# Reordering of the query transpose, its evacuation and the probability transposes that share a PSUM bank, in a hand-synchronised gated cross-attention plus top-2 MoE kernel

A Trainium2 kernel in raw Bass, reviewed for correctness before it was run.

## The reference

~~~python
import numpy as np
import jax
import jax.numpy as jnp
def _softmax(x, axis=-1):
    return jax.nn.softmax(x, axis=axis)
def _gelu(x):
    return jax.nn.gelu(x, approximate=True)
def _silu(x):
    return jax.nn.silu(x)
def _sigmoid(x):
    return jax.nn.sigmoid(x)
def _layernorm(x, axis=-1, eps=1e-05):
    m = jnp.mean(x, axis=axis, keepdims=True)
    v = jnp.var(x, axis=axis, keepdims=True)
    return (x - m) / jnp.sqrt(v + eps)
def _scatter_add(tgt, idx, src, axis=0):
    return tgt.at[idx].add(src)
def _segment_sum(src, seg, n):
    return jax.ops.segment_sum(src, seg, n)
kernel_name = 'mk_flamingo_gated_d1_seqx_r8_f60df6'
def setup_inputs(seed: int=0):
    np.random.seed(seed)
    _w = jnp.asarray
    def _rec_inputs():
        import jax
        import jax.numpy as jnp
        _rk = jax.random.key(seed)
        x = -0.0003929 + 0.9999 * jax.random.normal(jax.random.fold_in(_rk, 1), (16, 100, 128), jnp.float32)
        _lenS = 100 - jax.random.randint(jax.random.fold_in(_rk, 7), (16,), 0, max(1, 100 // 4) + 1, jnp.int32)
        _lenS2 = 1444 - jax.random.randint(jax.random.fold_in(_rk, 8), (16,), 0, max(1, 1444 // 4) + 1, jnp.int32)
        _ctx_1024P = jax.random.normal(jax.random.fold_in(_rk, 11), (16, 16, 128), jnp.float32)
        _ctx_1024c = jax.random.dirichlet(jax.random.fold_in(_rk, 511), 0.3 * jnp.ones((16,), jnp.float32), (16, 1444))
        _ctx_1024t = jnp.einsum('bsk,bkd->bsd', _ctx_1024c, _ctx_1024P)
        _ctx_1024t = _ctx_1024t * jax.lax.rsqrt(jnp.mean(jnp.square(_ctx_1024t)) + 1e-12) * 0.953939
        ctx_1024 = 2.81802e-05 + 1.00001 * (_ctx_1024t + 0.3 * jax.random.normal(jax.random.fold_in(_rk, 611), (16, 1444, 128), jnp.float32))
        _validS = jnp.arange(100)[None, :] < _lenS[:, None]
        _validS2 = jnp.arange(1444)[None, :] < _lenS2[:, None]
        _causal = jnp.tril(jnp.ones((100, 100), dtype=bool))
        mask_BxS2_fk0 = jnp.where(jnp.broadcast_to(_validS2[:, :], (16, 1444)), 0.0, 1.0).astype(jnp.float32)
        _g = jax.random.normal(jax.random.fold_in(_rk, 9001), (2, 1), jnp.float32)
        _g = jnp.sign(_g) * jnp.maximum(jnp.abs(_g), 1.0) + (_g == 0) * 1.0
        g_xattn = _g[0]
        g_ffn = _g[1]
        return (x, ctx_1024, mask_BxS2_fk0, g_xattn, g_ffn)
    x, ctx_1024, mask_BxS2_fk0, g_xattn, g_ffn = _rec_inputs()
    def _L0_xattn_setup():
        import jax, jax.numpy as jnp
        import numpy as np
        B, LQ, LK, D = (8, 256, 256, 128)
        key = jax.random.key(seed)
        k1, k2, k3, k4, k5 = jax.random.split(key, 5)
        inp = jax.random.normal(k1, (B, LQ, D), dtype=jnp.float32)
        memory = jax.random.normal(k2, (B, LK, D), dtype=jnp.float32)
        mask = (jax.random.uniform(k3, (B, LK)) < 0.15).astype(jnp.float32)
        w_input = jax.random.uniform(k4, (1, D), dtype=jnp.float32, minval=-1.0 / np.sqrt(D), maxval=1.0 / np.sqrt(D))
        dot_scale = jax.random.uniform(k5, (D,), dtype=jnp.float32, minval=0.0, maxval=1.0 / np.sqrt(D))
        return {'input': inp, 'memory': memory, 'mask': mask, 'w_input': w_input, 'dot_scale': dot_scale}
    _L0_xattn_all = _L0_xattn_setup()
    _L0_xattn_in = {k: v for k, v in _L0_xattn_all.items() if k in ('w_input', 'dot_scale')}
    del _L0_xattn_all
    def _L0_ffn_setup():
        import jax, jax.numpy as jnp
        import numpy as np
        B, S, D, F, E, TOPK = (4, 256, 128, 512, 8, 2)
        def _moe_forward(x, W_router, W_gate, W_up, W_down):
            logits = jnp.einsum('bsd,ed->bse', x, W_router)
            probs = jax.nn.softmax(logits, axis=-1)
            gates, indices = jax.lax.top_k(probs, TOPK)
            gates = gates / jnp.sum(gates, axis=-1, keepdims=True)
            weights = jnp.sum(gates[..., None] * jax.nn.one_hot(indices, E, dtype=x.dtype), axis=-2)
            weights_e = jnp.moveaxis(weights, -1, 0)
            def body(acc, params):
                wg, wu, wd, wt = params
                gate = jax.nn.silu(jnp.einsum('bsd,fd->bsf', x, wg))
                up = jnp.einsum('bsd,fd->bsf', x, wu)
                y = jnp.einsum('bsf,df->bsd', gate * up, wd)
                return (acc + wt[..., None] * y, None)
            out, _ = jax.lax.scan(body, jnp.zeros_like(x), (W_gate, W_up, W_down, weights_e))
            return out
        key = jax.random.key(seed)
        k1, k2, k3, k4, k5 = jax.random.split(key, 5)
        x = jax.random.normal(k1, (B, S, D), dtype=jnp.float32)
        W_router = jax.random.normal(k2, (E, D), dtype=jnp.float32) / np.sqrt(D)
        W_gate = jax.random.normal(k3, (E, F, D), dtype=jnp.float32) / np.sqrt(D)
        W_up = jax.random.normal(k4, (E, F, D), dtype=jnp.float32) / np.sqrt(D)
        W_down = jax.random.normal(k5, (E, D, F), dtype=jnp.float32) / np.sqrt(F)
        return {'x': x, 'W_router': W_router, 'W_gate': W_gate, 'W_up': W_up, 'W_down': W_down}
    _L0_ffn_all = _L0_ffn_setup()
    _L0_ffn_in = {k: v for k, v in _L0_ffn_all.items() if k in ('W_router', 'W_gate', 'W_up', 'W_down')}
    del _L0_ffn_all
    return {'x': x, 'ctx_1024': ctx_1024, 'mask_BxS2_fk0': mask_BxS2_fk0, 'g_xattn': g_xattn, 'g_ffn': g_ffn, 'L0_xattn_w_input': _L0_xattn_in['w_input'], 'L0_xattn_dot_scale': _L0_xattn_in['dot_scale'], 'L0_ffn_W_router': _L0_ffn_in['W_router'], 'L0_ffn_W_gate': _L0_ffn_in['W_gate'], 'L0_ffn_W_up': _L0_ffn_in['W_up'], 'L0_ffn_W_down': _L0_ffn_in['W_down']}
def reference(x, ctx_1024, mask_BxS2_fk0, g_xattn, g_ffn, L0_xattn_w_input, L0_xattn_dot_scale, L0_ffn_W_router, L0_ffn_W_gate, L0_ffn_W_up, L0_ffn_W_down):
    import jax
    import jax.numpy as jnp
    def _L0_xattn_ref(input, memory, mask, w_input, dot_scale):
        import jax, jax.numpy as jnp
        import numpy as np
        B, LQ, LK, D = (8, 256, 256, 128)
        input_dot = jnp.einsum('bqd,od->bqo', input, w_input)
        cross_dot = jnp.einsum('bqd,bkd->bqk', input * dot_scale, memory)
        att = input_dot + cross_dot - 1e+30 * mask[:, None, :]
        weight_one = jax.nn.softmax(att, axis=-1)
        output_one = jnp.einsum('bqk,bkd->bqd', weight_one, memory)
        return output_one
    def _L0_ffn_ref(x, W_router, W_gate, W_up, W_down):
        import jax, jax.numpy as jnp
        import numpy as np
        B, S, D, F, E, TOPK = (4, 256, 128, 512, 8, 2)
        def _moe_forward(x, W_router, W_gate, W_up, W_down):
            logits = jnp.einsum('bsd,ed->bse', x, W_router)
            probs = jax.nn.softmax(logits, axis=-1)
            gates, indices = jax.lax.top_k(probs, TOPK)
            gates = gates / jnp.sum(gates, axis=-1, keepdims=True)
            weights = jnp.sum(gates[..., None] * jax.nn.one_hot(indices, E, dtype=x.dtype), axis=-2)
            weights_e = jnp.moveaxis(weights, -1, 0)
            def body(acc, params):
                wg, wu, wd, wt = params
                gate = jax.nn.silu(jnp.einsum('bsd,fd->bsf', x, wg))
                up = jnp.einsum('bsd,fd->bsf', x, wu)
                y = jnp.einsum('bsf,df->bsd', gate * up, wd)
                return (acc + wt[..., None] * y, None)
            out, _ = jax.lax.scan(body, jnp.zeros_like(x), (W_gate, W_up, W_down, weights_e))
            return out
        return _moe_forward(x, W_router, W_gate, W_up, W_down)
    x = x + jnp.tanh(g_xattn[0]) * _L0_xattn_ref(_layernorm(x, axis=-1), ctx_1024, mask_BxS2_fk0, L0_xattn_w_input, L0_xattn_dot_scale)
    x = x + jnp.tanh(g_ffn[0]) * _L0_ffn_ref(_layernorm(x, axis=-1), L0_ffn_W_router, L0_ffn_W_gate, L0_ffn_W_up, L0_ffn_W_down)
    return x
_drawn_inputs = setup_inputs
def setup_inputs(seed=0):
    import zlib
    import numpy as np
    out = dict(_drawn_inputs(seed))
    spreads = {}
    factors = {}
    for name, (base, spread) in spreads.items():
        noise = np.random.default_rng([zlib.crc32(name.encode()), seed]).standard_normal(out[name].shape)
        drawn = base * np.exp(spread * noise) if base else spread * noise
        out[name] = jnp.asarray(drawn.astype(out[name].dtype))
    for name, factor in factors.items():
        out[name] = (out[name] * factor).astype(out[name].dtype)
    return out
~~~

## The kernel before

This version failed with a data race:

~~~text
PsumBankConflict: PSUM bank conflict (core 0): Activation READ(psum) and the earlier PE WRITE(psum) both use PSUM bank 5, partitions 0-31, and nothing orders them: the earlier instruction is PE instruction #37 and engine Activation is only synchronized with PE instructions through #36. Two engines may not access one 2048-byte PSUM bank within the same 32-partition quadrant at the same time, reads included and whether or not their bytes overlap (here partitions 0-127 on PE and 0-120 on Activation): the bank is one single-ported RAM per partition and the hardware does not arbitrate. On trn2 the NEFF runs to completion and NRT reports TRAINIUM_NC_ERROR_TYPE_PSUM_COLLISION (NRT_EXEC_COMPLETED_WITH_ERR, code 1004), a colliding read can return corrupted data and a colliding Activation or DVE write is mostly dropped; measured for every pairing of a PE write, an Activation read or write and a DVE read or write in one block, clean across quadrants and across banks. Order the two with a semaphore wait, or put them on different banks. (neuron-cc's scheduler fences such pairs, in a pass concourse does not run; Tile serializes the accesses to each PSUM bank.)
Prior Instruction I-1221 :  PE Matmult wait:S[xn_done]>=3 out=[dt.float32@psum_set+2960:[[4096, 128], [1, 100]]] in=[dt.float32@identity_set:[[128, 100], [1, 100]], dt.float32@xn_set:[[256, 100], [1, 128]]] start_tensor_calc=True stop_tensor_calc=True is_transpose=True tile_size=(128, 128) tile_position=(0, 0)  update:S[qT_raw]++1
[cut]
~~~

~~~python
from contextlib import ExitStack
import concourse.bass as bass
from concourse import mybir
ALU = mybir.AluOpType
ACT = mybir.ActivationFunctionType
F32 = mybir.dt.float32
I32 = mybir.dt.int32
X = mybir.AxisListType.X
P = 128
CHUNKS = 12
GROUPS = 3
GROUP = CHUNKS // GROUPS
RING = 4
NEG = -1e30
LOWEST = -3.0e38
EPS = 1e-5
def key_order(keys):
    full, extra = divmod(keys, CHUNKS)
    rows = [full + (c < extra) for c in range(CHUNKS)]
    starts = [sum(rows[:c]) for c in range(CHUNKS)]
    return rows, starts
def build(nc, x, ctx, mask, g_xattn, g_ffn, w_input, dot_scale, w_router, w_gate, w_up, w_down, out):
    B, Q, D = x.shape
    K = ctx.shape[1]
    E = w_router.shape[1]
    F = w_gate.shape[2]
    FC = F // P
    rows, starts = key_order(K)
    full = K // CHUNKS
    extra = K - full * CHUNKS
    group_start = [starts[g * GROUP] for g in range(GROUPS)] + [K]
    assert D == P and Q + GROUP * Q <= 512 and B % RING == 0
    mask_scaled = nc.dram_tensor("mask_scaled", [B, K], F32).ap()
    with ExitStack() as stack:
        def sb(name, shape, dt=F32):
            return stack.enter_context(nc.sbuf_tensor(name, shape, dt))
        def sem(name):
            return stack.enter_context(nc.semaphore(name))
        psum = stack.enter_context(nc.psum_tensor("psum", [P, 8, 512], F32))
        scores_ps = psum[:, 0:3, :].rearrange("p a n -> p (a n)")
        ctxT_ps = [psum[:, 3, :], psum[:, 4, :]]
        probsT_ps = [psum[:, 5, :], psum[:, 6, :]]
        attn_ps = psum[:, 7, 0:D]
        identity = sb("identity", [P, P])
        x_all = sb("x_all", [Q, B, D])
        x2_all = sb("x2_all", [Q, B, D])
        mask_rows = sb("mask_rows", [B, K])
        mask_neg = sb("mask_neg", [B, K])
        maskb = sb("maskb", [Q, 2, K])
        wi_col = sb("wi_col", [P, 1])
        ds_col = sb("ds_col", [P, 1])
        gates_in = sb("gates_in", [P, 2])
        tanh_g = sb("tanh_g", [P, 2])
        wr_sb = sb("wr_sb", [P, E])
        wg_sb = sb("wg_sb", [P, E, F])
        wu_sb = sb("wu_sb", [P, E, F])
        wd_sb = sb("wd_sb", [P, E, FC, D])
        ctx_sb = [sb(f"ctx_sb{s}", [full + 1, CHUNKS, D]) for s in range(RING)]
        ctxT = sb("ctxT", [P, K])
        stats1 = sb("stats1", [Q, 6])
        mv1 = sb("mv1", [Q, 2])
        rstd1 = sb("rstd1", [Q, 1])
        var1 = sb("var1", [Q, 1])
        var2 = sb("var2", [Q, 1])
        power = sb("power", [Q, 1])
        xn = sb("xn", [Q, 2, D])
        qT = sb("qT", [P, 2, Q])
        scores = sb("scores", [Q, 2, K])
        probs = sb("probs", [Q, 2, K])
        probsT = sb("probsT", [P, CHUNKS, Q])
        rowmax = sb("rowmax", [Q, 2])
        negmax = sb("negmax", [Q, 2])
        rowsum = sb("rowsum", [Q, 2])
        recip = sb("recip", [Q, 2])
        gain = sb("gain", [Q, 2])
        stats2 = sb("stats2", [Q, 6])
        mv2 = sb("mv2", [Q, 2])
        rstd2 = sb("rstd2", [Q, 1])
        xn2 = sb("xn2", [Q, 2, D])
        xT2 = sb("xT2", [P, 2, Q])
        logits = sb("logits", [Q, B, E])
        expert_i = sb("expert_i", [Q, B, E], I32)
        expert_m8 = sb("expert_m8", [Q, B, E])
        eq = sb("eq", [Q, B, E])
        first = sb("first", [Q, B, E])
        second = sb("second", [Q, B, E])
        rest = sb("rest", [Q, B, E])
        weights = sb("weights", [Q, B, E])
        m1 = sb("m1", [Q, B])
        m2 = sb("m2", [Q, B])
        idx = sb("idx", [Q, B])
        t2 = sb("t2", [Q, B])
        t1 = sb("t1", [Q, B])
        den = sb("den", [Q, B])
        gate1 = sb("gate1", [Q, B])
        gate2 = sb("gate2", [Q, B])
        xT_all = sb("xT_all", [P, B, Q])
        xT_e = sb("xT_e", [P, 2, Q])
        sil = sb("sil", [Q, 2, F])
        hid = sb("hid", [Q, 2, F])
        hidT = sb("hidT", [P, 2, FC, Q])
        out_sb = sb("out_sb", [Q, 2, D])
        x_first = sem("x_first")
        x_rest = sem("x_rest")
        small_loaded = sem("small_loaded")
        mask_raw = sem("mask_raw")
        mask_scaled_done = sem("mask_scaled_done")
        mask_stored = sem("mask_stored")
        mask_loaded = [sem(f"mask_loaded{s}") for s in range(2)]
        ctx_loaded = [sem(f"ctx_loaded{s}") for s in range(RING)]
        weights_loaded = sem("weights_loaded")
        identity_zeroed = sem("identity_zeroed")
        identity_done = sem("identity_done")
        var1_done = sem("var1_done")
        var2_done = sem("var2_done")
        power_set = sem("power_set")
        tanh_done = sem("tanh_done")
        stats1_done = sem("stats1_done")
        mv1_done = sem("mv1_done")
        rstd1_done = sem("rstd1_done")
        xn_done = sem("xn_done")
        qT_raw = sem("qT_raw")
        qT_done = sem("qT_done")
        ctxT_raw = sem("ctxT_raw")
        ctxT_act = sem("ctxT_act")
        ctxT_dve = sem("ctxT_dve")
        scores_raw = sem("scores_raw")
        scores_done = sem("scores_done")
        negmax_done = sem("negmax_done")
        probs_done = sem("probs_done")
        probsT_raw = sem("probsT_raw")
        probsT_done = sem("probsT_done")
        attn_raw = sem("attn_raw")
        recip_done = sem("recip_done")
        gain_done = sem("gain_done")
        x2_done = sem("x2_done")
        stats2_done = sem("stats2_done")
        mv2_done = sem("mv2_done")
        rstd2_done = sem("rstd2_done")
        xn2_done = sem("xn2_done")
        xT2_raw = sem("xT2_raw")
        xT2_done = sem("xT2_done")
        logits_raw = sem("logits_raw")
        logits_done = sem("logits_done")
        iota_done = sem("iota_done")
        route_step = sem("route_step")
        t2_done = sem("t2_done")
        xTe_done = sem("xTe_done")
        gu_done = sem("gu_done")
        sil_done = sem("sil_done")
        hid_done = sem("hid_done")
        hidT_raw = sem("hidT_raw")
        hidT_done = sem("hidT_done")
        y_done = sem("y_done")
        out_done = sem("out_done")
        out_stored = sem("out_stored")
        def wait(eng, semaphore, value):
            if not isinstance(value, int) or value > 0:
                eng.wait_ge(semaphore, value)
        def over_batches(eng, step):
            step(0, 0)
            step(0, 1)
            with eng.Fori(0, (B - RING) // RING) as i:
                for k in range(2, RING + 2):
                    step(i, k)
            for k in range(B - RING + 2, B):
                step(0, k)
        def apart(eng):
            eng.nop(nofuse=True)
        block = stack.enter_context(nc.Block())
        @block.sync
        def _(sp):
            def load_ctx(b, slot):
                sp.dma_start(ctx_sb[slot][0:full, :, :],
                             ctx[b, 0:full * CHUNKS, :].rearrange("(p c) d -> p c d", c=CHUNKS)).then_inc(ctx_loaded[slot], 16)
                sp.dma_start(ctx_sb[slot][full:full + 1, 0:extra, :],
                             ctx[b, full * CHUNKS:K, :].rearrange("(p c) d -> p c d", p=1)).then_inc(ctx_loaded[slot], 16)
            def load_mask(b, slot):
                sp.dma_start(maskb[:, slot, :], mask_scaled[b, :].partition_broadcast(Q)).then_inc(mask_loaded[slot], 16)
            sp.dma_start(mask_rows[:, :], mask).then_inc(mask_raw, 16)
            sp.dma_start(x_all[:, 0:1, :], x[0:1, :, :].rearrange("b q d -> q b d")).then_inc(x_first, 16)
            load_ctx(0, 0)
            sp.dma_start(x_all[:, 1:B, :], x[1:B, :, :].rearrange("b q d -> q b d")).then_inc(x_rest, 16)
            load_ctx(1, 1)
            sp.wait_ge(mask_scaled_done, 1)
            sp.dma_start(mask_scaled, mask_neg[:, :]).then_inc(mask_stored, 16)
            sp.wait_ge(mask_stored, 16)
            load_mask(0, 0)
            load_mask(1, 1)
            load_ctx(2, 2)
            load_ctx(3, 3)
            with sp.Fori(0, (B - RING) // RING) as i:
                for k in range(RING):
                    sp.wait_ge(scores_done, i * RING + k + 1)
                    load_mask(i * RING + (k + 2), k % 2)
                    sp.wait_ge(attn_raw, i * RING + k + 1)
                    load_ctx(i * RING + (k + RING), k)
            for k in range(B - RING, B - 2):
                sp.wait_ge(scores_done, k + 1)
                load_mask(k + 2, k % 2)
            for b in range(B):
                sp.wait_ge(out_done, b + 1)
                sp.dma_start(out[b, :, :], out_sb[:, b % 2, :]).then_inc(out_stored, 16)
            sp.wait_ge(out_stored, 16 * B)
        @block.gpsimd
        def _(pool):
            nc.gpsimd.memset(identity[:, :], 0.0).then_inc(identity_zeroed, 1)
            pool.wait_ge(identity_zeroed, 1)
            nc.gpsimd.affine_select(out=identity[:, :], in_=identity[:, :], compare_op=ALU.not_equal, fill=1.0,
                                    base=0, pattern=[[-1, P]], channel_multiplier=1).then_inc(identity_done, 1)
            nc.gpsimd.iota(expert_i[:, :, :], pattern=[[0, B], [1, E]], base=-E, channel_multiplier=0).then_inc(iota_done, 1)
            nc.gpsimd.memset(power[:, :], -0.5).then_inc(power_set, 1)
            pool.wait_ge(power_set, 1)
            for mv, var, rstd, mv_done, var_done, rstd_done in ((mv1, var1, rstd1, mv1_done, var1_done, rstd1_done),
                                                                (mv2, var2, rstd2, mv2_done, var2_done, rstd2_done)):
                with pool.Fori(0, B) as b:
                    pool.wait_ge(mv_done, b + 1)
                    apart(pool)
                    nc.gpsimd.tensor_scalar(var[:, :], mv[:, 1:2], EPS, None, ALU.add).then_inc(var_done, 1)
                    pool.wait_ge(var_done, b + 1)
                    nc.gpsimd.tensor_tensor(rstd[:, :], var[:, :], power[:, :], ALU.pow).then_inc(rstd_done, 1)
        @block.scalar
        def _(act):
            act.dma_start(wi_col[:, :], w_input.rearrange("o d -> d o")).then_inc(small_loaded, 16)
            act.dma_start(ds_col[:, :], dot_scale.rearrange("(d o) -> d o", o=1)).then_inc(small_loaded, 16)
            act.dma_start(gates_in[:, 0:1], g_xattn.partition_broadcast(P)).then_inc(small_loaded, 16)
            act.dma_start(gates_in[:, 1:2], g_ffn.partition_broadcast(P)).then_inc(small_loaded, 16)
            act.dma_start(wr_sb[:, :], w_router).then_inc(weights_loaded, 16)
            act.dma_start(wg_sb[:, :, :], w_gate).then_inc(weights_loaded, 16)
            act.dma_start(wu_sb[:, :, :], w_up).then_inc(weights_loaded, 16)
            act.dma_start(wd_sb[:, :, :, :], w_down).then_inc(weights_loaded, 16)
            act.wait_ge(small_loaded, 64)
            nc.scalar.activation(tanh_g[:, :], gates_in[:, :], ACT.Tanh).then_inc(tanh_done, 1)
            def evacuate_ctxT(i, k):
                b = i * RING + k
                act.wait_ge(ctxT_raw, b * GROUPS + 1)
                wait(act, scores_raw, b)
                nc.scalar.activation(ctxT[:, 0:group_start[1]], ctxT_ps[(k * GROUPS) % 2][:, 0:group_start[1]],
                                     ACT.Identity, bias=wi_col[:, 0:1], scale=ds_col[:, 0:1]).then_inc(ctxT_act, 1)
            def evacuate_qT(i, k):
                b = i * RING + k
                act.wait_ge(qT_raw, b + 1)
                nc.scalar.activation(qT[:, k % 2, :], probsT_ps[((k - 2) * GROUPS) % 2][:, GROUP * Q:GROUP * Q + Q],
                                     ACT.Copy).then_inc(qT_done, 1)
            def evacuate_probsT(i, k, g):
                b = i * RING + k
                act.wait_ge(probsT_raw, b * GROUPS + g + 1)
                wait(act, attn_raw, b)
                n = rows[g * GROUP]
                nc.scalar.activation(probsT[0:n, g * GROUP:(g + 1) * GROUP, :],
                                     probsT_ps[(k * GROUPS + g) % 2][0:n, 0:GROUP * Q].rearrange("p (c q) -> p c q", c=GROUP),
                                     ACT.Copy).then_inc(probsT_done, 1)
            def step(i, k):
                b = i * RING + k
                if k > 0:
                    for g in range(GROUPS):
                        evacuate_probsT(i, k - 1, g)
                        if g == 0 and k + 1 < B:
                            evacuate_qT(i, k + 1)
                elif k + 1 < B:
                    evacuate_qT(i, k + 1)
                if k + 1 < B:
                    evacuate_ctxT(i, k + 1)
                act.wait_ge(negmax_done, b + 1)
                wait(act, probsT_raw, (b - 1) * GROUPS)
                nc.scalar.activation(probs[:, k % 2, :], scores[:, k % 2, :], ACT.Exp, bias=negmax[:, k % 2:k % 2 + 1],
                                     accum_out=rowsum[:, k % 2:k % 2 + 1]).then_inc(probs_done, 1)
            evacuate_qT(0, 0)
            evacuate_ctxT(0, 0)
            over_batches(act, step)
            for g in range(GROUPS):
                evacuate_probsT(0, B - 1, g)
            with act.Fori(0, B // 2) as i:
                for k in range(2):
                    b = i * 2 + k
                    act.wait_ge(xT2_raw, b + 1)
                    nc.scalar.activation(xT2[:, k, :], ctxT_ps[k][:, 0:Q], ACT.Copy).then_inc(xT2_done, 1)
            act.wait_ge(route_step, 10)
            nc.scalar.activation(t2[:, :], t1[:, :], ACT.Exp).then_inc(t2_done, 1)
            with act.Fori(0, B) as i:
                for e in range(E + 1):
                    n = i * E + e
                    if e < E:
                        act.wait_ge(gu_done, n + 1)
                        act.wait_ge(hid_done, n)
                        nc.scalar.activation(sil[:, e % 2, :], psum[0:Q, e % 2, :], ACT.Silu).then_inc(sil_done, 1)
                    if e > 0:
                        act.wait_ge(hidT_raw, n)
                        nc.scalar.activation(hidT[:, (e - 1) % 2, :, :], psum[:, 4 + (e - 1) % 2, 0:FC * Q].rearrange(
                            "p (c q) -> p c q", c=FC), ACT.Copy).then_inc(hidT_done, 1)
        @block.vector
        def _(dve):
            dve.wait_ge(mask_raw, 16)
            nc.vector.tensor_scalar(mask_neg[:, :], mask_rows[:, :], NEG, None, ALU.mult).then_inc(mask_scaled_done, 1)
            dve.wait_ge(small_loaded, 64)
            dve.wait_ge(tanh_done, 1)
            def layer_norm(i, k):
                b = i * RING + k
                dve.wait_ge(x_first if k == 0 else x_rest, 16)
                wait(dve, mv1_done, b)
                nc.vector.bn_stats(stats1[:, :], x_all[:, b, :]).then_inc(stats1_done, 1)
                dve.wait_ge(stats1_done, b + 1)
                wait(dve, xn_done, b)
                apart(dve)
                nc.vector.bn_aggr(mv1[:, :], stats1[:, :]).then_inc(mv1_done, 1)
                dve.wait_ge(mv1_done, b + 1)
                dve.wait_ge(rstd1_done, b + 1)
                wait(dve, qT_raw, b - 1)
                nc.vector.tensor_scalar(xn[:, k % 2, :], x_all[:, b, :], mv1[:, 0:1], rstd1[:, 0:1],
                                        ALU.subtract, ALU.mult).then_inc(xn_done, 1)
            def evacuate_ctxT(i, k, g):
                b = i * RING + k
                dve.wait_ge(ctxT_raw, b * GROUPS + g + 1)
                n = group_start[g + 1] - group_start[g]
                nc.vector.tensor_scalar(ctxT[:, group_start[g]:group_start[g + 1]], ctxT_ps[(k * GROUPS + g) % 2][:, 0:n],
                                        ds_col[:, 0:1], wi_col[:, 0:1], ALU.mult, ALU.add).then_inc(ctxT_dve, 1)
            def residual(i, k):
                b = i * RING + k
                s = slice(k % 2, k % 2 + 1)
                dve.wait_ge(probs_done, b + 1)
                nc.vector.reciprocal(recip[:, s], rowsum[:, s]).then_inc(recip_done, 1)
                dve.wait_ge(recip_done, b + 1)
                nc.vector.tensor_scalar(gain[:, s], recip[:, s], tanh_g[0:Q, 0:1], None, ALU.mult).then_inc(gain_done, 1)
                dve.wait_ge(gain_done, b + 1)
                dve.wait_ge(attn_raw, b + 1)
                nc.vector.scalar_tensor_tensor(out=x2_all[:, b, :], in0=attn_ps[0:Q, :], scalar=gain[:, s], in1=x_all[:, b, :],
                                               op0=ALU.mult, op1=ALU.add).then_inc(x2_done, 1)
            def step(i, k):
                b = i * RING + k
                if k + 1 < B:
                    layer_norm(i, k + 1)
                s = slice(k % 2, k % 2 + 1)
                dve.wait_ge(scores_raw, b + 1)
                dve.wait_ge(mask_loaded[k % 2], i * (16 * RING // 2) + 16 * (k // 2 + 1))
                wait(dve, probs_done, b - 1)
                apart(dve)
                nc.vector.tensor_tensor_reduce(out=scores[:, k % 2, :], in0=scores_ps[0:Q, 0:K], in1=maskb[:, k % 2, :],
                                               scale=1.0, scalar=LOWEST, op0=ALU.add, op1=ALU.max,
                                               accum_out=rowmax[:, s]).then_inc(scores_done, 1)
                dve.wait_ge(scores_done, b + 1)
                nc.vector.tensor_scalar(negmax[:, s], rowmax[:, s], -1.0, None, ALU.mult).then_inc(negmax_done, 1)
                if k + 1 < B:
                    evacuate_ctxT(i, k + 1, 1)
                    evacuate_ctxT(i, k + 1, 2)
                if k > 0:
                    residual(i, k - 1)
            layer_norm(0, 0)
            evacuate_ctxT(0, 0, 1)
            evacuate_ctxT(0, 0, 2)
            over_batches(dve, step)
            residual(0, B - 1)
            def norm2(i, k, n):
                b = i * 2 + k
                dve.wait_ge(x2_done, b + 1)
                nc.vector.bn_stats(stats2[:, :], x2_all[:, b, :]).then_inc(stats2_done, 1)
                dve.wait_ge(stats2_done, b + 1)
                apart(dve)
                nc.vector.bn_aggr(mv2[:, :], stats2[:, :]).then_inc(mv2_done, 1)
                dve.wait_ge(mv2_done, b + 1)
                dve.wait_ge(rstd2_done, b + 1)
                nc.vector.tensor_scalar(xn2[:, k, :], x2_all[:, b, :], mv2[:, 0:1], rstd2[:, 0:1],
                                        ALU.subtract, ALU.mult).then_inc(xn2_done, 1)
                dve.wait_ge(xn2_done, b + 1)
                dve.wait_ge(logits_raw, b + 1)
                nc.vector.tensor_copy(logits[:, b, :], probsT_ps[k][0:Q, 0:E]).then_inc(logits_done, 1)
                nc.vector.tensor_copy(xT_all[:, b, :], xT2[:, k, :]).then_inc(logits_done, 1)
            with dve.Fori(0, B // 2) as i:
                for k in range(2):
                    norm2(i, k, 0)
            steps = [0]
            def link(ins):
                steps[0] += 1
                ins.then_inc(route_step, 1)
                dve.wait_ge(route_step, steps[0])
            def wide(a):
                return a[:, :].unsqueeze(2).to_broadcast([Q, B, E])
            dve.wait_ge(logits_done, 2 * B)
            dve.wait_ge(iota_done, 1)
            link(nc.vector.tensor_copy(expert_m8[:, :, :], expert_i[:, :, :]))
            link(nc.vector.tensor_reduce(m1[:, :], logits[:, :, :], axis=X, op=ALU.max))
            link(nc.vector.tensor_tensor(eq[:, :, :], logits[:, :, :], wide(m1), ALU.is_equal))
            link(nc.vector.tensor_tensor(eq[:, :, :], eq[:, :, :], expert_m8[:, :, :], ALU.mult))
            link(nc.vector.tensor_reduce(idx[:, :], eq[:, :, :], axis=X, op=ALU.min))
            link(nc.vector.tensor_tensor(first[:, :, :], expert_m8[:, :, :], wide(idx), ALU.is_equal))
            link(nc.vector.scalar_tensor_tensor(out=rest[:, :, :], in0=first[:, :, :], scalar=LOWEST, in1=logits[:, :, :],
                                                op0=ALU.mult, op1=ALU.add))
            link(nc.vector.tensor_reduce(m2[:, :], rest[:, :, :], axis=X, op=ALU.max))
            link(nc.vector.tensor_tensor(eq[:, :, :], rest[:, :, :], wide(m2), ALU.is_equal))
            link(nc.vector.tensor_tensor(t1[:, :], m2[:, :], m1[:, :], ALU.subtract))
            link(nc.vector.tensor_tensor(eq[:, :, :], eq[:, :, :], expert_m8[:, :, :], ALU.mult))
            link(nc.vector.tensor_reduce(idx[:, :], eq[:, :, :], axis=X, op=ALU.min))
            link(nc.vector.tensor_tensor(second[:, :, :], expert_m8[:, :, :], wide(idx), ALU.is_equal))
            dve.wait_ge(t2_done, 1)
            link(nc.vector.tensor_scalar(den[:, :], t2[:, :], 1.0, None, ALU.add))
            link(nc.vector.reciprocal(gate1[:, :], den[:, :]))
            link(nc.vector.tensor_tensor(gate2[:, :], gate1[:, :], t2[:, :], ALU.mult))
            link(nc.vector.tensor_tensor(first[:, :, :], first[:, :, :], wide(gate1), ALU.mult))
            link(nc.vector.tensor_tensor(second[:, :, :], second[:, :, :], wide(gate2), ALU.mult))
            link(nc.vector.tensor_tensor(weights[:, :, :], first[:, :, :], second[:, :, :], ALU.add))
            with dve.Fori(0, B // 2) as i:
                for k in range(2):
                    b = i * 2 + k
                    wait(dve, y_done, b)
                    nc.vector.tensor_copy(xT_e[:, k, :], xT_all[:, b, :]).then_inc(xTe_done, 1)
                    for e in range(E):
                        n = b * E + e
                        dve.wait_ge(sil_done, n + 1)
                        wait(dve, hidT_raw, n)
                        nc.vector.scalar_tensor_tensor(
                            out=hid[:, e % 2, :], in0=sil[:, e % 2, :], scalar=weights[:, b, e:e + 1],
                            in1=psum[0:Q, 2 + e % 2, :], op0=ALU.mult, op1=ALU.mult).then_inc(hid_done, 1)
                    dve.wait_ge(y_done, b + 1)
                    dve.wait_ge(out_stored, b * 16)
                    nc.vector.scalar_tensor_tensor(out=out_sb[:, k, :], in0=psum[0:Q, 6, 0:D], scalar=tanh_g[0:Q, 1:2],
                                                   in1=x2_all[:, b, :], op0=ALU.mult, op1=ALU.add).then_inc(out_done, 1)
        @block.tensor
        def _(pe):
            pe.wait_ge(identity_done, 1)
            def transpose_q(i, k):
                b = i * RING + k
                pe.wait_ge(xn_done, b + 1)
                nc.tensor.transpose(probsT_ps[((k - 2) * GROUPS) % 2][:, GROUP * Q:GROUP * Q + Q], xn[:, k % 2, :],
                                    identity[0:Q, 0:Q]).then_inc(qT_raw, 1)
            def transpose_ctx(i, k):
                b = i * RING + k
                slot = k % RING
                pe.wait_ge(ctx_loaded[slot], i * 32 + 32 * (k // RING + 1))
                for g in range(GROUPS):
                    if g == 2:
                        pe.wait_ge(ctxT_act, b + 1)
                    else:
                        wait(pe, ctxT_dve, 2 * b - 1 + g)
                    for c in range(g * GROUP, (g + 1) * GROUP):
                        at = starts[c] - group_start[g]
                        last = nc.tensor.transpose(ctxT_ps[(k * GROUPS + g) % 2][:, at:at + rows[c]],
                                                   ctx_sb[slot][0:rows[c], c, :], identity[0:rows[c], 0:rows[c]])
                    last.then_inc(ctxT_raw, 1)
            def score(i, k):
                b = i * RING + k
                pe.wait_ge(qT_done, b + 1)
                pe.wait_ge(ctxT_act, b + 1)
                pe.wait_ge(ctxT_dve, 2 * b + 2)
                wait(pe, scores_done, b)
                for n in range(0, K, 512):
                    m = min(512, K - n)
                    last = nc.tensor.matmul(scores_ps[0:Q, n:n + m], qT[:, k % 2, :], ctxT[:, n:n + m], start=True, stop=True)
                last.then_inc(scores_raw, 1)
            def transpose_probs(i, k, q_too):
                b = i * RING + k
                pe.wait_ge(probs_done, b + 1)
                for g in range(GROUPS):
                    wait(pe, probsT_done, b * GROUPS + g - 1)
                    for c in range(g * GROUP, (g + 1) * GROUP):
                        at = (c - g * GROUP) * Q
                        last = nc.tensor.transpose(probsT_ps[(k * GROUPS + g) % 2][0:rows[c], at:at + Q],
                                                   probs[:, k % 2, starts[c]:starts[c] + rows[c]], identity[0:Q, 0:Q])
                    last.then_inc(probsT_raw, 1)
                    if g == 0 and q_too:
                        transpose_q(i, k + 2)
            def attend(i, k):
                b = i * RING + k
                wait(pe, x2_done, b)
                for g in range(GROUPS):
                    pe.wait_ge(probsT_done, b * GROUPS + g + 1)
                    for c in range(g * GROUP, (g + 1) * GROUP):
                        last = nc.tensor.matmul(attn_ps[0:Q, :], probsT[0:rows[c], c, :], ctx_sb[k % RING][0:rows[c], c, :],
                                                start=(c == 0), stop=(c == CHUNKS - 1))
                last.then_inc(attn_raw, 1)
            def step(i, k):
                score(i, k)
                if k > 0:
                    transpose_probs(i, k - 1, k + 1 < B)
                elif k + 1 < B:
                    transpose_q(i, k + 1)
                if k + 1 < B:
                    transpose_ctx(i, k + 1)
                if k > 0:
                    attend(i, k - 1)
            transpose_q(0, 0)
            transpose_ctx(0, 0)
            over_batches(pe, step)
            transpose_probs(0, B - 1, False)
            attend(0, B - 1)
            pe.wait_ge(weights_loaded, 64)
            pe.wait_ge(x2_done, B)
            with pe.Fori(0, B // 2) as i:
                for k in range(2):
                    b = i * 2 + k
                    pe.wait_ge(xn2_done, b + 1)
                    nc.tensor.transpose(ctxT_ps[k][:, 0:Q], xn2[:, k, :], identity[0:Q, 0:Q]).then_inc(xT2_raw, 1)
                    pe.wait_ge(xT2_done, b + 1)
                    nc.tensor.matmul(probsT_ps[k][0:Q, 0:E], xT2[:, k, :], wr_sb[:, :], start=True, stop=True).then_inc(logits_raw, 1)
            pe.wait_ge(route_step, 19)
            def gate_up(b, k, e, n):
                wait(pe, hid_done, n - 1 if isinstance(n, int) else n)
                nc.tensor.matmul(psum[0:Q, e % 2, :], xT_e[:, k, :], wg_sb[:, e, :], start=True, stop=True)
                nc.tensor.matmul(psum[0:Q, 2 + e % 2, :], xT_e[:, k, :], wu_sb[:, e, :], start=True, stop=True).then_inc(gu_done, 1)
            def down(b, e, n):
                pe.wait_ge(hid_done, n + 1)
                for c in range(FC):
                    last = nc.tensor.transpose(psum[:, 4 + e % 2, c * Q:(c + 1) * Q], hid[:, e % 2, c * P:(c + 1) * P], identity[0:Q, 0:Q])
                last.then_inc(hidT_raw, 1)
                pe.wait_ge(hidT_done, n + 1)
                if e == 0:
                    wait(pe, out_done, b)
                for c in range(FC):
                    last = nc.tensor.matmul(psum[0:Q, 6, 0:D], hidT[:, e % 2, c, :], wd_sb[:, e, c, :],
                                            start=(e == 0 and c == 0), stop=(e == E - 1 and c == FC - 1))
                if e == E - 1:
                    last.then_inc(y_done, 1)
            with pe.Fori(0, B // 2) as i:
                for k in range(2):
                    b = i * 2 + k
                    pe.wait_ge(xTe_done, b + 1)
                    for e in range(E):
                        gate_up(b, k, e, b * E + e)
                        down(b, e, b * E + e)
_IN = ["x", "ctx", "mask", "g_xattn", "g_ffn", "w_input", "dot_scale", "w_router", "w_gate", "w_up", "w_down"]
def kernel(**inputs):
    import numpy as np
    import concourse.bacc as bacc
    from concourse.bass_utils import run_bass_kernel_spmd
    a = {k: np.asarray(v) for k, v in inputs.items()}
    mask = a["mask_BxS2_fk0"]
    K = mask.shape[1]
    rows, _ = key_order(K)
    order = np.concatenate([np.arange(rows[c]) * CHUNKS + c for c in range(CHUNKS)])
    E, F, D = a["L0_ffn_W_gate"].shape
    laid = {
        "x": a["x"],
        "ctx": a["ctx_1024"],
        "mask": mask[:, order],
        "g_xattn": a["g_xattn"],
        "g_ffn": a["g_ffn"],
        "w_input": a["L0_xattn_w_input"],
        "dot_scale": a["L0_xattn_dot_scale"],
        "w_router": a["L0_ffn_W_router"].T,
        "w_gate": a["L0_ffn_W_gate"].transpose(2, 0, 1),
        "w_up": a["L0_ffn_W_up"].transpose(2, 0, 1),
        "w_down": a["L0_ffn_W_down"].reshape(E, D, F // P, P).transpose(3, 0, 2, 1),
    }
    nc = bacc.Bacc("TRN2", target_bir_lowering=False, num_devices=1)
    arrays, args = {}, []
    for name in _IN:
        v = np.ascontiguousarray(laid[name])
        arrays[f"in_{name}"] = v
        args.append(nc.dram_tensor(f"in_{name}", v.shape, mybir.dt.from_np(v.dtype), kind="ExternalInput").ap())
    out = nc.dram_tensor("out_0", a["x"].shape, F32, kind="ExternalOutput").ap()
    build(nc, *args, out)
    r = run_bass_kernel_spmd(nc, [arrays], core_ids=[0])
    return r.results[0]["out_0"]
~~~

## The change

The kernel runs 16 batches of gated cross-attention and then a dense-evaluated top-2 mixture of experts, with every engine ordered by explicit semaphores. The next batch's query transpose shares a PSUM bank with the first group of transposed probabilities. This version issues the query transpose before that group's transposes. ScalarE then waits for the whole group through `probsT_raw` before it reads either the query or the probabilities from the bank.

~~~diff
--- before.py
+++ after.py
@@ -253,11 +253,12 @@
             def step(i, k):
                 b = i * RING + k
                 if k > 0:
                     for g in range(GROUPS):
+                        if g == 0 and k + 1 < B:
+                            act.wait_ge(probsT_raw, (b - 1) * GROUPS + 1)
+                            evacuate_qT(i, k + 1)
                         evacuate_probsT(i, k - 1, g)
-                        if g == 0 and k + 1 < B:
-                            evacuate_qT(i, k + 1)
                 elif k + 1 < B:
                     evacuate_qT(i, k + 1)
                 if k + 1 < B:
                     evacuate_ctxT(i, k + 1)
@@ -449,15 +450,15 @@
                 b = i * RING + k
                 pe.wait_ge(probs_done, b + 1)
                 for g in range(GROUPS):
                     wait(pe, probsT_done, b * GROUPS + g - 1)
+                    if g == 0 and q_too:
+                        transpose_q(i, k + 2)
                     for c in range(g * GROUP, (g + 1) * GROUP):
                         at = (c - g * GROUP) * Q
                         last = nc.tensor.transpose(probsT_ps[(k * GROUPS + g) % 2][0:rows[c], at:at + Q],
                                                    probs[:, k % 2, starts[c]:starts[c] + rows[c]], identity[0:Q, 0:Q])
                     last.then_inc(probsT_raw, 1)
-                    if g == 0 and q_too:
-                        transpose_q(i, k + 2)
             def attend(i, k):
                 b = i * RING + k
                 wait(pe, x2_done, b)
                 for g in range(GROUPS):
~~~

## The check

The check is the build for the chip, then a run in the instruction-level simulator with its race detector on. The run must end, and the outputs must be finite and agree with the reference within bounds. The ways it can end:

A. it passes
B. a data race: two accesses to the same memory (SBUF, PSUM or DRAM) that nothing orders, a PSUM bank conflict among them
C. a semaphore race: a wait that different increments can meet, or an increment or clear that is not ordered with a wait and can change what the wait sees
D. deadlock or hang: instructions wait on each other for ever, whether the build finds the cycle, the simulator stops, or the run times out
E. NaN or inf turns up in an output or on the way
F. wrong values: finite, but they differ from the reference by more than the check allows
G. a read of memory that was never written or still holds another tile's data, or an access out of bounds
H. the build refuses the kernel: no space, an operand or instruction that the hardware rules do not allow, or a check of the builder such as low-precision accumulation
I. the chip stops the program with an error

## The review, before the run

Numbers used: B=16, K=1444, rows 121 (four chunks) and 120 (eight), group starts 0/484/964/1444, E=8. Batch b's probability groups are n=3b+g, in bank 5+n%2.

**The changed area, banks 5 and 6.**
- In step b, PE reaches `transpose_q` for batch b+1 after `wait(pe, probsT_done, b * GROUPS + g - 1)`. The earlier group in the same bank has therefore been read.
- `score(b)` has waited for `qT_done` ≥ b+1, so all earlier query reads are finished.
- ScalarE now runs `act.wait_ge(probsT_raw, (b - 1) * GROUPS + 1)` before `evacuate_qT`. PE has finished all five transposes into that bank by then.
- PE's next write there is g=2. It waits for g=0's `probsT_done`, which follows the query read in ScalarE's order. The reported conflict is closed.
- Transposes overwrite only their own columns, 400:500 against 0:400, so the query data survives.
- `qT` reuse: the group-0 signal follows `score(b)`, hence also `score(b-1)`.
- No new cycle: `transpose_q(b+1)` needs DVE's `layer_norm(b+1)`, which needs only PE step b-1.

**Rest of attention.**
- Banks 3/4: g=0 and g=1 wait for `ctxT_dve` ≥ 2b-1 and 2b, and g=2 waits for `ctxT_act` ≥ b+1. Each matches the last reader of its bank.
- Banks 0–2 are guarded by `scores_done`, and bank 7 by `x2_done` and `attn_raw`.
- `probs`, `scores`, `probsT`, `rowsum` and `negmax` each have a wait that covers the use two batches back (one batch back for `probsT`).
- `ctx_loaded` counts 32 per use and `mask_loaded` 16. Each reload follows the consumer's semaphore.
- `over_batches` covers 0, 1, 2–13, 14, 15 with the right parities.

**Second norm, router and routing.** Banks 3/4 are held by `xT2_done`. Banks 5/6 are held by `xn2_done`, which follows the logits copies in DVE order. `route_step` reaches 10 at `t1` and 19 at `weights`, as its waiters expect.

**Expert loop, the least trustworthy place.** PE runs, for each expert, `gate_up(b, k, e, b * E + e)` and then `down(b, e, b * E + e)`. Inside `down` it signals `hidT_raw` and then blocks on `pe.wait_ge(hidT_done, n + 1)`.

ScalarE's loop is skewed by one expert. At trip e it first does `act.wait_ge(gu_done, n + 1)` and the SiLU for e. Only then does it evacuate `hidT` for e-1.

Trace of batch 0:
1. PE `gate_up(0)` brings `gu_done` to 1.
2. ScalarE e=0 brings `sil_done` to 1. DVE brings `hid_done` to 1.
3. PE `down(0)` transposes, brings `hidT_raw` to 1, and waits for `hidT_done` ≥ 1.
4. ScalarE at e=1 waits for `gu_done` ≥ 2. The evacuation that would bring `hidT_done` to 1 comes after this wait in its stream.
5. `gu_done` reaches 2 only in PE's `gate_up(1)`, which comes after `down(0)`.

PE waits for ScalarE and ScalarE waits for PE. DVE waits for `sil_done` ≥ 2 and SP for `out_done` ≥ 1. Nothing else increments either semaphore. ScalarE's order needs PE to issue `gate_up(e+1)` ahead of `down(e)`, and this loop does not.

The previous run stopped in attention, so the expert loop had not been exercised. The change does not touch it.

**Other failures that could come first.** The change adds no new kind of instruction, and the earlier version built and ran into attention. Masked scores stay finite near -1e30, and the -3e38 sentinel also stays finite. The code before the expert loop shows no unwritten read, and each semaphore has one ordered producer or is waited for at its full total.

Chances: A 2%, B 5%, C 1%, D 89%, E 1%, F 1%, G 0.5%, H 0.3%, I 0.2%.

Forecast: D.

## The result

The version deadlocked.

~~~text
DeadlockException: Deadlock detected!
simulate(): machine quiescent with 5 timeline(s) still parked — deadlock:
  core 0 I-1001: parked on SemWait { wait: SyncWait { sync_type: semaphore, id: 151, ant_name: Some("sil_done"), wait_mode: sem_ge_reg, wait_value: None, wait_reg: Some("DVE_tmp_998") }, receive_overhead_ns: 11 }
  core 0 I-164: parked on SemWait { wait: SyncWait { sync_type: semaphore, id: 156, ant_name: Some("out_done"), wait_mode: sem_ge_imm, wait_value: Some(1), wait_reg: None }, receive_overhead_ns: 0 }
  core 0 I-1766: parked on SemWait { wait: SyncWait { sync_type: semaphore, id: 154, ant_name: Some("hidT_done"), wait_mode: sem_ge_reg, wait_value: None, wait_reg: Some("PE_tmp_1758") }, receive_overhead_ns: 12 }
  core 0 I-2018: parked on SemWait { wait: SyncWait { sync_type: semaphore, id: 96, ant_name: Some("barrier_Pool_Activation_PE_DVE_SP_gather"), wait_mode: sem_ge_imm, wait_value: Some(4), wait_reg: None }, receive_overhead_ns: 8 }
  core 0 I-479: parked on SemWait { wait: SyncWait { sync_type: semaphore, id: 150, ant_name: Some("gu_done"), wait_mode: sem_ge_reg, wait_value: None, wait_reg: Some("Activation_tmp_476") }, receive_overhead_ns: 4 }
  Core 0: ACT waits for PE, PE waits for ACT.
  The program has branches, so an instruction said to be still to come may never run.
  Core 0: ACT is stuck at I-479 (EventSemaphore, just before kernel.py:287): gu_done (Sem150) is 1 and must be >= 2. PE I-1757 (Matmult, kernel.py:498) adds 1 on each pass of its loop, and PE is stuck in that loop at I-1766; 15 more instructions would add to it.
  Core 0: PE is stuck at I-1766 (EventSemaphore, just before kernel.py:508): hidT_done (Sem154) is 0 and must be >= 1. ACT I-482 (Activation, kernel.py:290) would add 1, but comes 2 instructions after I-479, where ACT is stuck; 7 more instructions would add to it.
  Core 0: DVE is stuck at I-1001 (EventSemaphore, just before kernel.py:410): sil_done (Sem151) is 1 and must be >= 2. ACT I-475 (Activation, kernel.py:287) adds 1 on each pass of its loop, and ACT is stuck in that loop at I-479; 7 more instructions would add to it.
  Core 0: SP is stuck at I-164 (DMACopy, kernel.py:203): out_done (Sem156) is 0 and must be >= 1. DVE I-1067 (TensorScalarPtr, kernel.py:415) would add 1, but comes 30 instructions after I-1001, where DVE is stuck; 1 more instruction would add to it.
[cut]
~~~

## The repair

A later version passed the same check. Against the failing version:

~~~diff
--- before.py
+++ after.py
@@ -283,7 +283,7 @@
                     n = i * E + e
                     if e < E:
                         act.wait_ge(gu_done, n + 1)
-                        act.wait_ge(hid_done, n)
+                        act.wait_ge(hid_done, n - 1 if e > 0 else n)
                         nc.scalar.activation(sil[:, e % 2, :], psum[0:Q, e % 2, :], ACT.Silu).then_inc(sil_done, 1)
                     if e > 0:
                         act.wait_ge(hidT_raw, n)
@@ -406,7 +406,7 @@
                     for e in range(E):
                         n = b * E + e
                         dve.wait_ge(sil_done, n + 1)
-                        wait(dve, hidT_raw, n)
+                        wait(dve, hidT_raw, n - 1 if e > 0 else n)
                         nc.vector.scalar_tensor_tensor(
                             out=hid[:, e % 2, :], in0=sil[:, e % 2, :], scalar=weights[:, b, e:e + 1],
                             in1=psum[0:Q, 2 + e % 2, :], op0=ALU.mult, op1=ALU.mult).then_inc(hid_done, 1)
@@ -493,7 +493,7 @@
                     nc.tensor.matmul(probsT_ps[k][0:Q, 0:E], xT2[:, k, :], wr_sb[:, :], start=True, stop=True).then_inc(logits_raw, 1)
             pe.wait_ge(route_step, 19)
             def gate_up(b, k, e, n):
-                wait(pe, hid_done, n - 1 if isinstance(n, int) else n)
+                wait(pe, hid_done, n - 1 if e > 0 else n)
                 nc.tensor.matmul(psum[0:Q, e % 2, :], xT_e[:, k, :], wg_sb[:, e, :], start=True, stop=True)
                 nc.tensor.matmul(psum[0:Q, 2 + e % 2, :], xT_e[:, k, :], wu_sb[:, e, :], start=True, stop=True).then_inc(gu_done, 1)
             def down(b, e, n):
@@ -513,9 +513,11 @@
                 for k in range(2):
                     b = i * 2 + k
                     pe.wait_ge(xTe_done, b + 1)
-                    for e in range(E):
-                        gate_up(b, k, e, b * E + e)
-                        down(b, e, b * E + e)
+                    for e in range(E + 1):
+                        if e < E:
+                            gate_up(b, k, e, b * E + e)
+                        if e > 0:
+                            down(b, e - 1, b * E + e - 1)
 _IN = ["x", "ctx", "mask", "g_xattn", "g_ffn", "w_input", "dot_scale", "w_router", "w_gate", "w_up", "w_down"]
 def kernel(**inputs):
     import numpy as np
~~~

## Which parts matter

Each of these was run through the same check:

- only the part of the repair at lines 286 to 286 (from `act.wait_ge(hid_done, n)`) of the failing version: deadlocked, as before
- only the part of the repair at lines 409 to 409 (from `wait(dve, hidT_raw, n)`) of the failing version: deadlocked, as before
- only the part of the repair at lines 496 to 496 (from `wait(pe, hid_done, n - 1 if isinstance(n, int) else n)`) of the failing version: deadlocked, as before
- only the part of the repair at lines 516 to 518 (from `for e in range(E):`) of the failing version: passed the check

## Why

The fault lies in the expert loop, where PE and ScalarE step through the experts in incompatible orders. The change does not touch that loop.

**PE order.** For each expert, PE runs `gate_up(b, k, e, b * E + e)` and then `down(b, e, b * E + e)`. `down` transposes `hid`, raises `hidT_raw`, and then blocks on `pe.wait_ge(hidT_done, n + 1)`. So the wait for expert 0's evacuation stands before `gate_up` of expert 1.

**ScalarE order.** The loop `for e in range(E + 1):` is skewed by one expert. In trip e it first waits with `act.wait_ge(gu_done, n + 1)` and does the SiLU of expert e. Only then does it evacuate `hidT` of expert e-1. So the wait for expert 1's gate and up products stands before the evacuation of expert 0.

**Events in batch 0.**
1. PE's `gate_up` for expert 0 brings `gu_done` to 1.
2. ScalarE's trip e=0 brings `sil_done` to 1, and DVE forms `hid`.
3. PE's `down` for expert 0 raises `hidT_raw` and waits for `hidT_done` ≥ 1.
4. ScalarE's trip e=1 waits for `gu_done` ≥ 2.

Each engine's missing increment lies behind the other's wait. The tool reports the same values: `gu_done` is 1 and needs 2, `hidT_done` is 0 and needs 1.

DVE (`sil_done` 1, needs 2) and SP (`out_done` 0, needs 1) are only downstream of this. The fifth parked timeline waits on the barrier gather for 4. By elimination that is Pool, whose own work is finished.

**What cures it.** The loop rewrite in PE decides it. It runs `for e in range(E + 1):` with `gate_up(b, k, e, b * E + e)` ahead of `down(b, e - 1, b * E + e - 1)`. Within a batch, `gu_done` then reaches n+2 before PE blocks on the evacuation of expert n, so ScalarE can pass its wait and reach that evacuation. For the batch's last expert, ScalarE's extra trip reaches the evacuation with no `gu_done` wait.

Applied alone, this part passed the check. It removes no wait and weakens none, so it cures the cycle rather than hiding it.

**What does not matter for the failure.** Three edits relax waits from n to n - 1 for e > 0: `act.wait_ge(hid_done, n)`, `wait(dve, hidT_raw, n)` and the wait in `gate_up`. Each alone deadlocked as before, because none lets ScalarE past `gu_done` ≥ 2.

They let the two-slot buffers `sil` and `hid`, and the PSUM bank pairs, be refilled after the use two experts back instead of one. In `gate_up`, `isinstance(n, int)` is never true, since `n` comes from a `Fori` variable, so the stricter wait always applied there.

**The change under review.** The simulator reached the expert loop without the earlier bank 5 report. The passing version keeps the reordered transposes, so they are not at fault.

**Not settled.** The version before the change has the same expert loop and would meet the same cycle once past its bank conflict (not run). Removing ScalarE's skew instead, so that it evacuates expert e in trip e, should also break the cycle (not run). Nothing shown measures what the relaxed waits gain.

## On a chip

By the code, a chip would hang as well: ScalarE and PE each wait for an increment that stands later in the other's own stream, so neither can move. The Trainium skill, "Debugging Trainium Hangs", names an unsatisfiable set of semaphore waits as a cause of kernel hangs, which end at the execution timeout; no chip run is shown.

## The review in hindsight

The review was right in both letter and cause. The deciding step was to trace batch 0 with numbers in the untouched expert loop, up to "ScalarE at e=1 waits for `gu_done` ≥ 2. The evacuation that would bring `hidT_done` to 1 comes after this wait in its stream." The tool's values for `gu_done`, `hidT_done`, `sil_done` and `out_done` agree with it.

Two further judgements held. It noted that the earlier run had stopped in attention, so the expert loop had not been exercised. It also closed the bank 5 conflict by order, and the passing version keeps those lines. Its remark that ScalarE's order "needs PE to issue `gate_up(e+1)` ahead of `down(e)`" is the part of the repair that passed alone.

No real flaw shows in the deciding argument.

## What to carry to other kernels

When one engine's loop is skewed by a stage, as with an extra trip that handles item e-1 after item e, write out the first two trips of every engine that exchanges semaphores with it. For each blocking wait, check that the increment does not stand behind the partner's own blocked wait. When a fix removes an early failure, review the code after that point as if it were new, because the earlier run never reached it. Relaxing waits on buffer reuse does not break a cycle formed by other waits; here three such edits, each run alone, still deadlocked.
